# A change to a kernel

A Trainium2 kernel in raw Bass. Each change is traced through the code before it is run; then its result is given, and at the end why.

## The inputs

From the reference program:

~~~python
kernel_name = 'mk_sandwich_d1_jaxref_r8_c92947'
_drawn_inputs = setup_inputs
def setup_inputs(seed: int=0):
    np.random.seed(seed)
    _w = jnp.asarray
    def _L0_attn_setup():
        import jax, jax.numpy as jnp
        import numpy as np
        import math
        B, T, D = (4, 512, 256)
        H = 16
        HD = D // H
        L = 64
        K_TOP = 4
        key = jax.random.key(seed)
        ks = jax.random.split(key, 10)
        lim = 1.0 / math.sqrt(D)
        u = lambda k, shape: jax.random.uniform(k, shape, jnp.float32, -lim, lim)
        return {'hidden_states': jax.random.normal(ks[0], (B, T, D), jnp.float32), 'Wq': u(ks[1], (D, D)), 'bq': u(ks[2], (D,)), 'Wk': u(ks[3], (D, D)), 'bk': u(ks[4], (D,)), 'Wv': u(ks[5], (D, D)), 'bv': u(ks[6], (D,)), 'Wo': u(ks[7], (D, D)), 'bo': u(ks[8], (D,)), 'latent_keys': jax.random.normal(ks[9], (L, D), jnp.float32) * 0.1}
    _L0_attn_in = _L0_attn_setup()
    def _L0_ffn_setup():
        import jax, jax.numpy as jnp
        import numpy as np
        HIDDEN = 256
        INTER = 688
        LUT_SIZE = 16
        def _ghost_linear(x, idx, lut):
            w = lut[idx]
            return jnp.einsum('bsh,oh->bso', x, w)
        key = jax.random.key(seed)
        k_x, k_lut, k_g, k_u, k_d = jax.random.split(key, 5)
        x = jax.random.normal(k_x, (2, 512, HIDDEN), dtype=jnp.float32)
        lut = jax.random.normal(k_lut, (LUT_SIZE,), dtype=jnp.float32) * 0.02
        gate_idx = jax.random.randint(k_g, (INTER, HIDDEN), 0, LUT_SIZE, dtype=jnp.int32)
        up_idx = jax.random.randint(k_u, (INTER, HIDDEN), 0, LUT_SIZE, dtype=jnp.int32)
        down_idx = jax.random.randint(k_d, (HIDDEN, INTER), 0, LUT_SIZE, dtype=jnp.int32)
        return {'x': x, 'lut': lut, 'gate_idx': gate_idx, 'up_idx': up_idx, 'down_idx': down_idx}
    _L0_ffn_in = _L0_ffn_setup()
    _d = {'L0_attn_hidden_states': _L0_attn_in['hidden_states'], 'L0_attn_Wq': _L0_attn_in['Wq'], 'L0_attn_bq': _L0_attn_in['bq'], 'L0_attn_Wk': _L0_attn_in['Wk'], 'L0_attn_bk': _L0_attn_in['bk'], 'L0_attn_Wv': _L0_attn_in['Wv'], 'L0_attn_bv': _L0_attn_in['bv'], 'L0_attn_Wo': _L0_attn_in['Wo'], 'L0_attn_bo': _L0_attn_in['bo'], 'L0_attn_latent_keys': _L0_attn_in['latent_keys'], 'L0_ffn_lut': _L0_ffn_in['lut'], 'L0_ffn_gate_idx': _L0_ffn_in['gate_idx'], 'L0_ffn_up_idx': _L0_ffn_in['up_idx'], 'L0_ffn_down_idx': _L0_ffn_in['down_idx']}
    _x0 = _d['L0_attn_hidden_states']
    _d['L0_attn_hidden_states'] = jax.random.normal(jax.random.fold_in(jax.random.key(seed), 1), (1, 2048, 256), dtype=_x0.dtype)
    del _x0
    return _d
def setup_inputs(seed=0):
    import zlib
    import numpy as np
    out = dict(_drawn_inputs(seed))
    spreads = {}
    factors = {'L0_attn_bq': 2.692}
    for name, (base, spread) in spreads.items():
        noise = np.random.default_rng([zlib.crc32(name.encode()), seed]).standard_normal(out[name].shape)
        drawn = base * np.exp(spread * noise) if base else spread * noise
        out[name] = jnp.asarray(drawn.astype(out[name].dtype))
    for name, factor in factors.items():
        out[name] = (out[name] * factor).astype(out[name].dtype)
    return out
~~~

## The kernel

This version passes the check below. Parts that the changes do not touch are left out, as marked.

~~~python
from contextlib import ExitStack
import concourse.bass as bass
from concourse import mybir
F32 = mybir.dt.float32
F32R = mybir.dt.float32r
I32 = mybir.dt.int32
ALU = mybir.AluOpType
ACT = mybir.ActivationFunctionType
AX_X = mybir.AxisListType.X
P = 128
T = 2048
D = 256
H = 16
# ... lines 14 to 17 left out
LUT = 16
EPS = 1e-5
KC = D // P
NT = 2
G = T // (NT * P)
GT = NT * P
HC = H // KC
J = H * L // P
LROW = L + K_TOP
FC = INTER // P
TAIL = INTER - FC * P
TU = 64
NC = FC + 1
GUW = FC * 2 * P + P
WALL = KC * GUW + NC * D
SENTINEL = 3.0e38
MARK = -3.0e38
PIECES = [(i * GUW // 4, GUW // 4) for i in range(4 * KC)] + [(KC * GUW + i * NC * D // 4, NC * D // 4) for i in range(4)]
PW = max(w for _, w in PIECES)
def build(nc, x_d, wq_d, bq_d, wv_d, bv_d, wo_d, bo_d, lat_d, latT_d, lut_d, gi_d, ui_d, di_d, out_d):
    ctx = ExitStack()
    with ctx:
        def sb(name, shape, dt=F32):
            return ctx.enter_context(nc.sbuf_tensor(name, shape, dt))
        def sem(name):
            return ctx.enter_context(nc.semaphore(name))
        x = sb("x", [P, G * NT, D])
        ident = sb("ident", [P, P])
# ... lines 46 to 52 left out
        whi = sb("whi", [P, 3, KC, D], F32R)
        wlo = sb("wlo", [P, 3, KC, D], F32R)
# ... lines 55 to 59 left out
        dn, y = late[:, 0:NT, :], late[:, NT:2 * NT, :]
        lb32 = late[:, :, :].rearrange("p (c t) d -> p c (t d)", c=KC)
        lbhi = sb("lbhi", [P, KC, HC * L], F32R)
        lblo = sb("lblo", [P, KC, HC * L], F32R)
        lw = sb("lw", [P, J, 2 * HD])
        lut = sb("lut", [P, LUT])
        dlut = sb("dlut", [P, LUT // 2])
        idx = sb("idx", [P, WALL], I32)
        bits = sb("bits", [P, 4, PW], I32)
        cand = sb("cand", [P, LUT // 2, PW])
        fhi = sb("fhi", [P, WALL], F32R)
        flo = sb("flo", [P, WALL], F32R)
# ... lines 72 to 78 left out
        xn = sb("xn", [P, NT, D])
        xThi = sb("xThi", [P, KC, GT], F32R)
        xTlo = sb("xTlo", [P, KC, GT], F32R)
        qhi = sb("qhi", [P, KC, GT], F32R)
        qlo = sb("qlo", [P, KC, GT], F32R)
        lg = [sb(f"lg{t}", [P, H, LROW]) for t in range(NT)]
        rep = [sb(f"rep{t}", [P, H, LROW]) for t in range(NT)]
        m8 = [sb(f"m8_{t}", [P, H, 8]) for t in range(NT)]
        e4 = [sb(f"e4_{t}", [P, H, K_TOP]) for t in range(NT)]
        w4 = [sb(f"w4_{t}", [P, H, K_TOP]) for t in range(NT)]
        s4 = [sb(f"s4_{t}", [P, H]) for t in range(NT)]
        r4 = [sb(f"r4_{t}", [P, H]) for t in range(NT)]
        pr = [sb(f"pr{t}", [P, H, L]) for t in range(NT)]
        mk = [sb(f"mk{t}", [P, H, L]) for t in range(NT)]
# ... lines 93 to 99 stand in the diff
        th = sb("th", [P, 2, GT])
        ga = sb("ga", [P, 2, GT])
        h32 = sb("h32", [P, 2, GT])
        hhi = sb("hhi", [P, NC, GT], F32R)
        hlo = sb("hlo", [P, NC, GT], F32R)
        LP = [ctx.enter_context(nc.psum_tensor(f"LP{t}", [P, H * L], F32)) for t in range(NT)]
        GU = [ctx.enter_context(nc.psum_tensor(f"GU{i}", [P, 2, GT], F32)) for i in range(2)]
        X = ctx.enter_context(nc.psum_tensor("X", [P, KC, GT], F32))
        Y = ctx.enter_context(nc.psum_tensor("Y", [P, NT, D], F32))
# ... lines 109 to 112 left out
        s_i = sem("indices_loaded")
# ... lines 114 to 117 left out
        s_dl = sem("lut_steps_made")
        s_bit = sem("index_bits_made")
        s_cand = sem("lut_candidates_made")
        s_sel = sem("lut_selected")
        s_sel_step = sem("lut_level_selected")
        s_fhi = sem("ffn_weights_hi_made")
        s_flo = sem("ffn_weights_lo_made")
# ... lines 125 to 130 left out
        s_xn = sem("xn_made")
        s_xT = sem("xT_in_psum")
        s_xThi = sem("xT_hi")
        s_xTlo = sem("xT_lo")
# ... lines 135 to 142 left out
        s_w4 = sem("top_exps")
        s_s4 = sem("top_sums")
        s_r4 = sem("top_reciprocals")
        s_sh = sem("logits_shifted")
        s_ex = sem("exps")
        s_mk = sem("masks")
        s_pr = sem("probs")
        s_pT = sem("pT_in_psum")
# ... lines 151 to 155 left out
        s_an = sem("attn_out_normed")
        s_x2 = sem("residual_made")
        s_rn = sem("residual_normed")
        s_rT = sem("rT_in_psum")
        s_rThi = sem("rT_hi")
        s_rTlo = sem("rT_lo")
# ... lines 162 to 165 left out
        s_hhi = sem("h_hi")
        s_hlo = sem("h_lo")
        s_dn = sem("down_in_psum")
        s_dnn = sem("down_normed")
        s_y = sem("out_made")
        s_out = sem("out_stored")
        N_LB = HC + 2
# ... lines 173 to 178 stand in the diff
            xg = x_d.rearrange("(g t p) d -> g p t d", p=P, t=NT)
            sp.dma_start(x[:, 0:NT, :], xg[0]).then_inc(s_x0, 16)
            sp.dma_start(w32[:, 0, :, :], wq_d.rearrange("(c p) n -> p c n", p=P)).then_inc(s_w, 16)
# ... lines 182 to 184 left out
            for h in range(HC):
                sp.dma_start(lb32[h * HD:(h + 1) * HD, :, h * L:(h + 1) * L],
                             latT_d.rearrange("(c h d) l -> h d c l", c=KC, h=HC)[h]).then_inc(s_lb, 16)
# ... lines 188 to 193 left out
            for g in range(1, G):
                sp.dma_start(x[:, g * NT:(g + 1) * NT, :], xg[g]).then_inc(s_xr, 16)
            def store(g):
                sp.wait_ge(s_y, g + 1)
                sp.dma_start(out_d[bass.ds(g * GT, GT), :].rearrange("(t p) d -> p t d", p=P), y[:, :, :])\
                  .then_inc(s_out, 16)
            with sp.Fori(0, G) as g:
                store(g)
            sp.wait_ge(s_out, 16 * (G + 1))
        @block.tensor
        def _(pe):
            def split3(out, lhs, rhs, first, last, skip=False):
                (lh, ll), (rh, rl) = lhs, rhs
# ... lines 207 to 218 stand in the diff
                    for c in range(KC):
                        last = split3(GU[0][:, m, :],
# ... lines 221 to 226 stand in the diff
                    for c in range(KC):
                        last = split3(LP[t][:, c * HC * L:(c + 1) * HC * L],
# ... lines 229 to 254 stand in the diff
                    for c in range(KC):
# ... lines 256 to 267 stand in the diff
                for f in range(NC):
                    if f >= 2:
                        pe.wait_ge(s_h, NC * g + f - 1)
                    if f < FC:
                        for u in range(2):
                            for c in range(KC):
                                at = c * GUW + (2 * f + u) * P
                                last = split3(GU[f % 2][:, u, :], [w[:, at:at + P] for w in (fhi, flo)],
                                              [w[:, c, :] for w in (rThi, rTlo)], c == 0, c == KC - 1)
                    else:
                        for c in range(KC):
                            at = c * GUW + 2 * FC * P
# ... lines 280 to 286 stand in the diff
                    pe.wait_ge(s_hlo, NC * g + f + 1)
                    at = KC * GUW + f * D
                    for t in range(NT):
                        last = split3(Y[:, t, :], [w[0:rows, f, t * P:(t + 1) * P] for w in (hhi, hlo)],
# ... lines 291 to 316 stand in the diff
            act.wait_ge(s_pad, 3)
            for c in range(KC):
                at = c * GUW
                pair = idx[:, at:at + 2 * FC * P].rearrange("p (f u n) -> p f u n", u=2, n=P)
                for u, src in ((0, gi_d), (1, ui_d)):
                    rows = src[c * P:(c + 1) * P, :]
                    act.dma_start(pair[:, :, u, :], rows[:, 0:FC * P].rearrange("p (f n) -> p f n", n=P))\
                       .then_inc(s_i, 16)
                    act.dma_start(idx[:, at + 2 * FC * P + u * TU:at + 2 * FC * P + u * TU + TAIL],
                                  rows[:, FC * P:INTER]).then_inc(s_i, 16)
            at = KC * GUW
# ... lines 328 to 346 stand in the diff
                    last = act.activation(qhi[:, m, :], GU[0][:, m, :], ACT.Identity, bias=bqv[:, 0, m:m + 1])
# ... lines 348 to 355 stand in the diff
                act.wait_ge(s_sh, NT * g + t + 1)
                act.activation(pr[t][:, :, :], pr[t][:, :, :], ACT.Exp, scale=HD ** -0.5).then_inc(s_ex, 1)
            def top_exps(g, t):
                act.wait_ge(s_e4, NT * g + t + 1)
                act.activation(w4[t][:, :, :], e4[t][:, :, :], ACT.Exp, scale=HD ** -0.5).then_inc(s_w4, 1)
            def probs_turned(g, t):
                act.wait_ge(s_pT, NT * g + t + 1)
                act.activation(pT[:, :, t * P:(t + 1) * P], LP[t][:, :].rearrange("p (j n) -> p j n", n=P), ACT.Copy)\
                   .then_inc(s_pTs, 1)
            def attn(g):
                act.wait_ge(s_a, g + 1)
                for m in range(KC):
# ... lines 368 to 379 stand in the diff
                act.activation(th[0:rows, f % 2, :], GU[f % 2][0:rows, 0, :], ACT.Tanh, scale=0.5).then_inc(s_th, 1)
            def h_hi(g, f):
                rows = P if f < FC else TAIL
# ... lines 383 to 392 stand in the diff
            for i in range(3):
# ... lines 394 to 454 stand in the diff
                dve.memset(spare[:, :], 0.0)
            def stats(k, src, g):
                for t in range(NT):
                    last = dve.bn_stats(st[k][:, t, :], src(t))
                last.then_inc(s_st[k], 1)
                dve.wait_ge(s_st[k], g + 1)
                held()
                for t in range(NT):
# ... lines 463 to 476 stand in the diff
            def low(dst, src, hi, done):
# ... lines 478 to 484 stand in the diff
                dve.wait_ge(s_qhi, g + 1)
                for m in range(KC):
                    last = biased_low(qlo[:, m, :], GU[0][:, m, :], bqv[:, 0, m:m + 1], qhi[:, m, :])
                last.then_inc(s_qlo, 1)
            def attn(g):
                dve.wait_ge(s_ahi, g + 1)
                for m in range(KC):
                    last = biased_low(alo[:, m, :], X[:, m, :], bqv[:, 1, m:m + 1], ahi[:, m, :])
# ... lines 493 to 503 stand in the diff
                if b == H:
                    last.then_inc(s_top, 1)
            def mark(g, t, a=0, b=H):
                for h in range(a, b):
                    last = dve.match_replace(rep[t][:, h, :], m8[t][:, h, :], lg[t][:, h, :], MARK)
                if b == H:
                    last.then_inc(s_rep, 1)
            def shift_top(g, t):
                dve.wait_ge(s_top, NT * g + t + 1)
                dve.tensor_tensor(e4[t][:, :, :], m8[t][:, :, K_TOP:2 * K_TOP],
                                  m8[t][:, :, K_TOP:K_TOP + 1].broadcast_to([P, H, K_TOP]), ALU.subtract)\
                   .then_inc(s_e4, 1)
            def masks(g, t):
                dve.wait_ge(s_w4, NT * g + t + 1)
                dve.tensor_reduce(s4[t][:, :], w4[t][:, :, :], AX_X, ALU.add).then_inc(s_s4, 1)
                dve.wait_ge(s_s4, NT * g + t + 1)
# ... lines 520 to 526 stand in the diff
            def gate(g, f):
                rows, at, u = (P, 0, 1) if f < FC else (TAIL, TU, 0)
                dve.wait_ge(s_th, NC * g + f + 1)
                dve.scalar_tensor_tensor(ga[0:rows, f % 2, :], th[0:rows, f % 2, :], 1.0, GU[f % 2][0:rows, 0, :],
                                         ALU.add, ALU.mult).then_inc(s_ga, 1)
                dve.wait_ge(s_ga, NC * g + f + 1)
                if f >= 2:
                    dve.wait_ge(s_hhi, NC * g + f - 1)
                    dve.wait_ge(s_hlo, NC * g + f - 1)
                dve.tensor_tensor(h32[0:rows, f % 2, :], ga[0:rows, f % 2, :],
                                  GU[f % 2][at:at + rows, u, :], ALU.mult).then_inc(s_h, 1)
            dve.wait_ge(s_x0, 16)
            stats_x(0)
            dve.wait_ge(s_whi, 1)
            low(lblo[:, :, :], lb32[:, :, :], lbhi[:, :, :], s_wlo)
            for i in range(3):
                dve.wait_ge(s_whi, i + 2)
# ... lines 544 to 630 stand in the diff
            pool.memset(lw[:, :, :], 0.0).then_inc(s_pad, 1)
            for c in range(KC):
                pool.memset(idx[:, c * GUW + 2 * FC * P:(c + 1) * GUW], 0)
            pool.memset(idx[:, KC * GUW + FC * D:WALL], 0).then_inc(s_pad, 2)
# ... lines 635 to 640 left out
            pool.memset(ident[:, :], 0.0).then_inc(s_cst, 1)
            pool.wait_ge(s_cst, 1)
            pool.affine_select(out=ident[:, :], in_=ident[:, :], compare_op=ALU.not_equal, fill=1.0,
                               base=0, pattern=[[-1, P]], channel_multiplier=1).then_inc(s_cst, 1)
            pool.wait_ge(s_cst, 2)
            def rstds(k, g):
                pool.wait_ge(s_mv[k], g + 1)
                pool.tensor_tensor(ve[k][:, :], mv[k][:, :, 1], eps[:, :], ALU.add).then_inc(s_ve[k], 1)
                pool.wait_ge(s_ve[k], g + 1)
                pool.tensor_tensor(rstd[k][:, :], ve[k][:, :], half[:, :], ALU.pow).then_inc(s_rs[k], 1)
                pool.wait_ge(s_rs[k], g + 1)
# ... lines 652 to 664 stand in the diff
            def probs(g, t):
                pool.wait_ge(s_ex, NT * g + t + 1)
                pool.wait_ge(s_mk, NT * g + t + 1)
                pool.tensor_tensor(pr[t][:, :, :], pr[t][:, :, :], mk[t][:, :, :], ALU.mult).then_inc(s_pr, 1)
            def h_lo(g, f):
                rows = P if f < FC else TAIL
                pool.wait_ge(s_hhi, NC * g + f + 1)
                pool.tensor_tensor(hlo[0:rows, f, :], h32[0:rows, f % 2, :], hhi[0:rows, f, :].bitcast(F32),
                                   ALU.subtract).then_inc(s_hlo, 1)
# ... lines 674 to 711 stand in the diff
    from concourse.bass_utils import run_bass_kernel_spmd
    def a(name):
# ... lines 714 to 727 left out
    out = nc.dram_tensor("out", (T, D), F32, kind="ExternalOutput").ap()
    build(nc, *args, out)
    r = run_bass_kernel_spmd(nc, [arrays], core_ids=[0])
    return r.results[0]["out"].reshape(1, T, D)
~~~

## The check

Each version is built for the chip and then run in the instruction-level simulator with its race detector on. The run must end, and the outputs must be finite and agree with the reference within bounds. A version can fail by a data race, a semaphore race, a deadlock, NaN or inf, wrong values, a read of memory that it has not written, or a refusal by the build. The simulator fills memory that was never written with NaN and refuses most reads of bytes that still belong to an earlier tile.

## Change 1, to the kernel above

~~~diff
--- before.py
+++ after.py
@@ -93,7 +93,6 @@
         ahi = sb("ahi", [P, KC, GT], F32R)
         alo = sb("alo", [P, KC, GT], F32R)
         an = sb("an", [P, NT, D])
-        x2 = sb("x2", [P, NT, D])
         rn = sb("rn", [P, NT, D])
         rThi = sb("rThi", [P, KC, GT], F32R)
         rTlo = sb("rTlo", [P, KC, GT], F32R)
@@ -173,6 +172,10 @@
         def after(eng, s, value):
             if not isinstance(value, int) or value > 0:
                 eng.wait_ge(s, value)
+        def tile_of(buffer, g, t):
+            if isinstance(g, int):
+                return buffer[:, NT * g + t, :]
+            return buffer[:, bass.ds(NT * g + t, 1), :].rearrange("p a d -> p (a d)")
         block = ctx.enter_context(nc.Block())
         @block.sync
         def _(sp):
@@ -207,12 +210,18 @@
                 pe.matmul(out, lh, rh, start=first, stop=False, skip_group_check=skip)
                 pe.matmul(out, lh, rl, start=False, stop=False, skip_group_check=skip)
                 return pe.matmul(out, ll, rh, start=False, stop=last, skip_group_check=skip)
-            def front(g):
-                pe.wait_ge(s_xn, g + 1)
+            def turn(src, done):
                 for t in range(NT):
                     for c in range(KC):
-                        last = pe.transpose(X[:, c, t * P:(t + 1) * P], xn[:, t, c * P:(c + 1) * P], ident[:, :])
-                last.then_inc(s_xT, 1)
+                        last = pe.transpose(GU[1][:, c, t * P:(t + 1) * P], src[:, t, c * P:(c + 1) * P], ident[:, :])
+                last.then_inc(done, 1)
+            def turn_x(g):
+                pe.wait_ge(s_xn, g + 1)
+                turn(xn, s_xT)
+            def turn_residual(g):
+                pe.wait_ge(s_rn, g + 1)
+                turn(rn, s_rT)
+            def q(g):
                 pe.wait_ge(s_xThi, g + 1)
                 pe.wait_ge(s_xTlo, g + 1)
                 for m in range(KC):
@@ -221,6 +230,12 @@
                                       [w[:, 0, c, m * P:(m + 1) * P] for w in (whi, wlo)],
                                       [w[:, c, :] for w in (xThi, xTlo)], c == 0, c == KC - 1)
                 last.then_inc(s_q, 1)
+            def v(g):
+                for m in range(KC):
+                    for c in range(KC):
+                        split3(X[:, m, :], [w[:, 1, c, m * P:(m + 1) * P] for w in (whi, wlo)],
+                               [w[:, c, :] for w in (xThi, xTlo)], m == 0 and c == 0, False, skip=True)
+            def logits(g):
                 pe.wait_ge(s_qhi, g + 1)
                 pe.wait_ge(s_qlo, g + 1)
                 for t in range(NT):
@@ -229,26 +244,24 @@
                                       [w[:, c, t * P:(t + 1) * P] for w in (qhi, qlo)],
                                       [w[:, c, :] for w in (lbhi, lblo)], True, True)
                     last.then_inc(s_l, 1)
-            def attend(g):
-                for m in range(KC):
-                    for c in range(KC):
-                        split3(X[:, m, :], [w[:, 1, c, m * P:(m + 1) * P] for w in (whi, wlo)],
-                               [w[:, c, :] for w in (xThi, xTlo)], m == 0 and c == 0, False, skip=True)
+            def turn_probs(g):
                 for t in range(NT):
                     pe.wait_ge(s_pr, NT * g + t + 1)
                     for j in range(J):
                         last = pe.transpose(LP[t][:, j * P:(j + 1) * P],
                                             pr[t][:, 2 * j:2 * j + 2, :].rearrange("p h l -> p (h l)"), ident[:, :])
                     last.then_inc(s_pT, 1)
+            def weigh(g):
                 pe.wait_ge(s_pTs, NT * g + NT)
                 for j in range(J):
                     r, m = 32 * (j % 4), j // 4
                     last = pe.matmul(X[r:r + 2 * HD, m, :], lw[:, j, :], pT[:, j, :], start=False,
                                      stop=True, skip_group_check=True)
                 last.then_inc(s_a, 1)
+            def attn_out(g):
                 pe.wait_ge(s_ahi, g + 1)
                 pe.wait_ge(s_alo, g + 1)
-                after(pe, s_dnn, g)
+                after(pe, s_dnn, g - 1)
                 for t in range(NT):
                     pe.matmul(Y[:, t, :], ones[:, :], bohi[:, :], start=True, stop=False)
                     pe.matmul(Y[:, t, :], ones[:, :], bolo[:, :], start=False, stop=False)
@@ -256,12 +269,6 @@
                         last = split3(Y[:, t, :], [w[:, c, t * P:(t + 1) * P] for w in (ahi, alo)],
                                       [w[:, 2, c, :] for w in (whi, wlo)], False, c == KC - 1)
                 last.then_inc(s_o, 1)
-            def turn_residual(g):
-                pe.wait_ge(s_rn, g + 1)
-                for t in range(NT):
-                    for c in range(KC):
-                        last = pe.transpose(X[:, c, t * P:(t + 1) * P], rn[:, t, c * P:(c + 1) * P], ident[:, :])
-                last.then_inc(s_rT, 1)
             def gate_up(g):
                 pe.wait_ge(s_rThi, g + 1)
                 pe.wait_ge(s_rTlo, g + 1)
@@ -280,7 +287,9 @@
                             last = split3(GU[f % 2][:, 0, :], [w[:, at:at + P] for w in (fhi, flo)],
                                           [w[:, c, :] for w in (rThi, rTlo)], c == 0, c == KC - 1)
                     last.then_inc(s_gu, 1)
-            def down(g):
+            def down(g, after_attn):
+                if after_attn:
+                    pe.wait_ge(s_an, g + 2)
                 for f in range(NC):
                     rows = P if f < FC else TAIL
                     pe.wait_ge(s_hhi, NC * g + f + 1)
@@ -291,26 +300,39 @@
                                       [w[0:rows, at:at + D] for w in (fhi, flo)], f == 0 and t == 0, f == NC - 1,
                                       skip=True)
                 last.then_inc(s_dn, 1)
-            def body(g):
-                front(g + 1)
-                turn_residual(g)
-                gate_up(g)
-                down(g)
-                attend(g + 1)
+            def body(g, ffn=True, attn=True, front=True):
+                if attn:
+                    turn_probs(g + 1)
+                if front:
+                    turn_x(g + 2)
+                if attn:
+                    weigh(g + 1)
+                if front:
+                    q(g + 2)
+                if attn:
+                    attn_out(g + 1)
+                if front:
+                    logits(g + 2)
+                if ffn:
+                    turn_residual(g)
+                if front:
+                    v(g + 2)
+                if ffn:
+                    gate_up(g)
+                    down(g, attn)
             pe.wait_ge(s_cst, 2)
             pe.wait_ge(s_whi, 5)
             pe.wait_ge(s_wlo, 5)
             pe.wait_ge(s_lb, 16 * N_LB)
-            front(0)
-            attend(0)
+            body(-2, ffn=False, attn=False)
+            body(-1, ffn=False)
             pe.wait_ge(s_fhi, len(PIECES))
             pe.wait_ge(s_flo, len(PIECES))
-            with pe.Fori(0, G - 2) as g:
+            body(0)
+            with pe.Fori(1, G - 2) as g:
                 body(g)
-            body(G - 2)
-            turn_residual(G - 1)
-            gate_up(G - 1)
-            down(G - 1)
+            body(G - 2, front=False)
+            body(G - 1, attn=False, front=False)
         @block.scalar
         def _(act):
             act.dma_start(lut[:, :], lut_d.rearrange("(a n) -> a n", a=1).broadcast_to([P, LUT])).then_inc(s_i, 16)
@@ -328,19 +350,17 @@
             act.dma_start(idx[:, at:at + FC * D].rearrange("p (f n) -> p f n", n=D),
                           di_d[0:FC * P, :].rearrange("(f p) n -> p f n", p=P)).then_inc(s_i, 16)
             act.dma_start(idx[0:TAIL, at + FC * D:at + NC * D], di_d[FC * P:INTER, :]).then_inc(s_i, 16)
-            def apply(k, dst, src, g, done, tiles):
+            def apply(k, dst, src, g, done):
                 act.wait_ge(s_nb[k], g + 1)
                 for t in range(NT):
                     last = act.activation(dst[:, t, :], src(t), ACT.Identity, bias=nb[k][:, t:t + 1],
                                           scale=rstd[k][:, t:t + 1])
                 last.then_inc(done, 1)
             def norm_x(g):
-                after(act, s_xT, g)
-                apply("x", xn, lambda t: x[:, NT * g + t, :] if isinstance(g, int)
-                      else x[:, bass.ds(NT * g + t, 1), :].rearrange("p a d -> p (a d)"), g, s_xn, None)
+                apply("x", xn, lambda t: tile_of(x, g, t), g, s_xn)
             def xT(g):
                 act.wait_ge(s_xT, g + 1)
-                act.activation(xThi[:, :, :], X[:, :, :], ACT.Copy).then_inc(s_xThi, 1)
+                act.activation(xThi[:, :, :], GU[1][:, :, :], ACT.Copy).then_inc(s_xThi, 1)
             def q(g):
                 act.wait_ge(s_q, g + 1)
                 for m in range(KC):
@@ -348,8 +368,6 @@
                 last.then_inc(s_qhi, 1)
             def logits(g, t):
                 act.wait_ge(s_l, NT * g + t + 1)
-                after(act, s_mk, NT * (g - 1) + t + 1)
-                after(act, s_sh, NT * (g - 1) + t + 1)
                 act.activation(lg[t][:, :, 0:L], LP[t][:, :].rearrange("p (h l) -> p h l", l=L), ACT.Copy)\
                    .then_inc(s_lg, 1)
             def exps(g, t):
@@ -368,12 +386,12 @@
                     last = act.activation(ahi[:, m, :], X[:, m, :], ACT.Identity, bias=bqv[:, 1, m:m + 1])
                 last.then_inc(s_ahi, 1)
             def norm_attn(g):
-                apply("a", an, lambda t: Y[:, t, :], g, s_an, None)
+                apply("a", an, lambda t: Y[:, t, :], g, s_an)
             def norm_residual(g):
-                apply("r", rn, lambda t: x2[:, t, :], g, s_rn, None)
+                apply("r", rn, lambda t: tile_of(x, g, t), g, s_rn)
             def rT(g):
                 act.wait_ge(s_rT, g + 1)
-                act.activation(rThi[:, :, :], X[:, :, :], ACT.Copy).then_inc(s_rThi, 1)
+                act.activation(rThi[:, :, :], GU[1][:, :, :], ACT.Copy).then_inc(s_rThi, 1)
             def tanh(g, f):
                 rows = P if f < FC else TAIL
                 act.wait_ge(s_gu, NC * g + f + 1)
@@ -383,10 +401,7 @@
                 act.wait_ge(s_h, NC * g + f + 1)
                 act.activation(hhi[0:rows, f, :], h32[0:rows, f % 2, :], ACT.Copy).then_inc(s_hhi, 1)
             def norm_down(g):
-                apply("d", dn, lambda t: Y[:, t, :], g, s_dnn, None)
-            def front_part(g):
-                xT(g)
-                q(g)
+                apply("d", dn, lambda t: Y[:, t, :], g, s_dnn)
             act.wait_ge(s_w, 16 * 6)
             act.wait_ge(s_lb, 16 * N_LB)
             act.activation(lbhi[:, :, :], lb32[:, :, :], ACT.Copy).then_inc(s_whi, 1)
@@ -394,61 +409,71 @@
                 act.activation(whi[:, i, :, :], w32[:, i, :, :], ACT.Copy).then_inc(s_whi, 1)
             act.activation(bohi[:, :], bo32[:, :], ACT.Copy).then_inc(s_whi, 1)
             norm_x(0)
-            xT(0)
-            q(0)
-            logits(0, 0)
-            logits(0, 1)
-            exps(0, 0)
-            top_exps(0, 0)
-            exps(0, 1)
-            top_exps(0, 1)
-            norm_x(1)
-            probs_turned(0, 0)
-            probs_turned(0, 1)
-            attn(0)
-            for i, (a, w) in enumerate(PIECES):
-                act.wait_ge(s_bit, i + 1)
-                for j in range(LUT // 2):
-                    last = act.activation(cand[:, j, 0:w], bits[:, 0, 0:w], ACT.Identity,
-                                          bias=lut[:, 2 * j:2 * j + 1], scale=dlut[:, j:j + 1])
-                last.then_inc(s_cand, 1)
-                act.wait_ge(s_sel, i + 1)
-                act.activation(fhi[:, a:a + w], cand[:, 0, 0:w], ACT.Copy, scale=1.0 if a < KC * GUW else 0.5)\
-                   .then_inc(s_fhi, 1)
-            def body(g, front=True, ahead=True):
-                if front:
-                    xT(g + 1)
-                norm_attn(g)
-                if front:
-                    q(g + 1)
-                    logits(g + 1, 0)
-                norm_residual(g)
-                if front:
-                    logits(g + 1, 1)
-                rT(g)
-                if front:
-                    top_exps(g + 1, 0)
-                    exps(g + 1, 0)
-                tanh(g, 0)
-                for f in range(1, NC):
-                    tanh(g, f)
-                    h_hi(g, f - 1)
-                    if front and f == 3:
-                        top_exps(g + 1, 1)
-                        exps(g + 1, 1)
-                h_hi(g, NC - 1)
-                if ahead:
-                    norm_x(g + 2)
-                if front:
+            def ffn_weights(pieces):
+                for i in pieces:
+                    a, w = PIECES[i]
+                    act.wait_ge(s_bit, i + 1)
+                    for j in range(LUT // 2):
+                        last = act.activation(cand[:, j, 0:w], bits[:, 0, 0:w], ACT.Identity,
+                                              bias=lut[:, 2 * j:2 * j + 1], scale=dlut[:, j:j + 1])
+                    last.then_inc(s_cand, 1)
+                    act.wait_ge(s_sel, i + 1)
+                    act.activation(fhi[:, a:a + w], cand[:, 0, 0:w], ACT.Copy, scale=1.0 if a < KC * GUW else 0.5)\
+                       .then_inc(s_fhi, 1)
+            def body(g, ffn=True, attn_=True, front=True, ahead=True):
+                if attn_:
                     probs_turned(g + 1, 0)
                     probs_turned(g + 1, 1)
-                norm_down(g)
-                if front:
+                if front:
+                    xT(g + 2)
+                if attn_:
                     attn(g + 1)
-            with act.Fori(0, G - 2) as g:
+                if front:
+                    q(g + 2)
+                if ffn and not front:
+                    rT(g)
+                if attn_:
+                    norm_attn(g + 1)
+                if front:
+                    logits(g + 2, 0)
+                    logits(g + 2, 1)
+                if ffn and front:
+                    rT(g)
+                if front and not ffn:
+                    top_exps(g + 2, 0)
+                    exps(g + 2, 0)
+                    top_exps(g + 2, 1)
+                    exps(g + 2, 1)
+                if ffn:
+                    tanh(g, 0)
+                    for f in range(1, NC):
+                        tanh(g, f)
+                        if front and f == 1:
+                            top_exps(g + 2, 0)
+                            exps(g + 2, 0)
+                        h_hi(g, f - 1)
+                        if attn_ and f == 2:
+                            norm_residual(g + 1)
+                        if front and f == 3:
+                            top_exps(g + 2, 1)
+                            exps(g + 2, 1)
+                    h_hi(g, NC - 1)
+                elif attn_:
+                    norm_residual(g + 1)
+                if ahead:
+                    norm_x(g + 3)
+                if ffn:
+                    norm_down(g)
+            body(-2, ffn=False, attn_=False)
+            ffn_weights(range(0, len(PIECES) // 2))
+            body(-1, ffn=False)
+            ffn_weights(range(len(PIECES) // 2, len(PIECES)))
+            body(0)
+            with act.Fori(1, G - 3) as g:
                 body(g)
-            body(G - 2, ahead=False)
-            body(G - 1, front=False, ahead=False)
+            body(G - 3, ahead=False)
+            body(G - 2, front=False, ahead=False)
+            body(G - 1, attn_=False, front=False, ahead=False)
         @block.vector
         def _(dve):
             def held():
@@ -463,14 +488,13 @@
                     last = dve.bn_aggr(mv[k][:, t, :], st[k][:, t, :])
                 last.then_inc(s_mv[k], 1)
             def stats_x(g):
-                stats("x", lambda t: x[:, NT * g + t, :] if isinstance(g, int)
-                      else x[:, bass.ds(NT * g + t, 1), :].rearrange("p a d -> p (a d)"), g)
+                stats("x", lambda t: tile_of(x, g, t), g)
             def stats_attn(g):
                 dve.wait_ge(s_o, g + 1)
                 stats("a", lambda t: Y[:, t, :], g)
             def stats_residual(g):
                 dve.wait_ge(s_x2, g + 1)
-                stats("r", lambda t: x2[:, t, :], g)
+                stats("r", lambda t: tile_of(x, g, t), g)
             def stats_down(g):
                 dve.wait_ge(s_dn, g + 1)
                 stats("d", lambda t: Y[:, t, :], g)
@@ -478,7 +502,7 @@
                 return dve.tensor_tensor(dst, src, hi.bitcast(F32), ALU.subtract).then_inc(done, 1)
             def xT(g):
                 dve.wait_ge(s_xThi, g + 1)
-                low(xTlo[:, :, :], X[:, :, :], xThi[:, :, :], s_xTlo)
+                low(xTlo[:, :, :], GU[1][:, :, :], xThi[:, :, :], s_xTlo)
             def biased_low(dst, src, bias, hi):
                 return dve.scalar_tensor_tensor(dst, src, bias, hi.bitcast(F32), ALU.add, ALU.subtract)
             def q(g):
@@ -493,11 +517,10 @@
                 last.then_inc(s_alo, 1)
             def rT(g):
                 dve.wait_ge(s_rThi, g + 1)
-                low(rTlo[:, :, :], X[:, :, :], rThi[:, :, :], s_rTlo)
+                low(rTlo[:, :, :], GU[1][:, :, :], rThi[:, :, :], s_rTlo)
             def top(g, t, a=0, b=H):
                 if a == 0:
                     dve.wait_ge(s_lg, NT * g + t + 1)
-                    after(dve, s_sh, NT * (g - 1) + t + 1)
                     held()
                 for h in range(a, b):
                     last = dve.max(m8[t][:, h, :], lg[t][:, h, :])
@@ -520,7 +543,6 @@
                 dve.reciprocal(r4[t][:, :], s4[t][:, :]).then_inc(s_r4, 1)
                 dve.wait_ge(s_r4, NT * g + t + 1)
                 dve.wait_ge(s_rep, NT * g + t + 1)
-                after(dve, s_pr, NT * (g - 1) + t + 1)
                 dve.scalar_tensor_tensor(mk[t][:, :, :], rep[t][:, :, 0:L], MARK,
                                          r4[t][:, :].rearrange("p (h a) -> p h a", a=1).broadcast_to([P, H, L]),
                                          ALU.is_equal, ALU.mult).then_inc(s_mk, 1)
@@ -544,87 +566,96 @@
                 low(wlo[:, i, :, :], w32[:, i, :, :], whi[:, i, :, :], s_wlo)
             dve.wait_ge(s_whi, 5)
             low(bolo[:, :], bo32[:, :], bohi[:, :], s_wlo)
-            xT(0)
-            q(0)
-            top(0, 0)
-            shift_top(0, 0)
-            mark(0, 0)
-            masks(0, 0)
-            top(0, 1)
-            shift_top(0, 1)
-            mark(0, 1)
-            masks(0, 1)
+            pairs = lut[:, :].rearrange("p (j e) -> p j e", e=2)
+            def ffn_weights(pieces):
+                if pieces[0] == 0:
+                    dve.wait_ge(s_i, 16 * (3 + 4 * KC))
+                    dve.tensor_tensor(dlut[:, :], pairs[:, :, 1], pairs[:, :, 0], ALU.subtract).then_inc(s_dl, 1)
+                    dve.wait_ge(s_dl, 1)
+                for i in pieces:
+                    a, w = PIECES[i]
+                    if i:
+                        dve.wait_ge(s_fhi, i)
+                    for b in range(4):
+                        last = dve.tensor_scalar(bits[:, b, 0:w], idx[:, a:a + w], 1 << b, None, ALU.bitwise_and)
+                    last.then_inc(s_bit, 1)
+                    dve.wait_ge(s_bit, i + 1)
+                    dve.wait_ge(s_cand, i + 1)
+                    for b in range(1, 4):
+                        step = 1 << (b - 1)
+                        for j in range(0, LUT // 2, 2 * step):
+                            last = dve.copy_predicated(cand[:, j, 0:w], bits[:, b, 0:w], cand[:, j + step, 0:w])
+                        if b < 3:
+                            last.then_inc(s_sel_step, 1)
+                            dve.wait_ge(s_sel_step, 2 * i + b)
+                    last.then_inc(s_sel, 1)
+                    dve.wait_ge(s_sel, i + 1)
+                    dve.wait_ge(s_fhi, i + 1)
+                    dve.scalar_tensor_tensor(flo[:, a:a + w], cand[:, 0, 0:w], 1.0 if a < KC * GUW else 0.5,
+                                             fhi[:, a:a + w].bitcast(F32), ALU.mult, ALU.subtract).then_inc(s_flo, 1)
+                    dve.wait_ge(s_flo, i + 1)
+            def body(g, ffn=True, attn_=True, front=True, ahead=True):
+                if front:
+                    xT(g + 2)
+                if attn_:
+                    attn(g + 1)
+                if front:
+                    q(g + 2)
+                if ffn and not front:
+                    rT(g)
+                if attn_:
+                    stats_attn(g + 1)
+                if front:
+                    top(g + 2, 0)
+                    shift_top(g + 2, 0)
+                if ffn and front:
+                    rT(g)
+                if front:
+                    mark(g + 2, 0)
+                if attn_ and front:
+                    stats_residual(g + 1)
+                if front:
+                    masks(g + 2, 0)
+                if ffn:
+                    gate(g, 0)
+                if front:
+                    top(g + 2, 1, 0, HC)
+                if ffn:
+                    gate(g, 1)
+                if attn_ and not front:
+                    stats_residual(g + 1)
+                if front:
+                    top(g + 2, 1, HC, H)
+                    shift_top(g + 2, 1)
+                if ffn:
+                    gate(g, 2)
+                if front:
+                    mark(g + 2, 1, 0, HC)
+                if ffn:
+                    gate(g, 3)
+                if front:
+                    mark(g + 2, 1, HC, H)
+                if ffn:
+                    gate(g, 4)
+                if front:
+                    masks(g + 2, 1)
+                if ffn:
+                    gate(g, 5)
+                if ahead:
+                    stats_x(g + 3)
+                if ffn:
+                    stats_down(g)
             dve.wait_ge(s_xr, 16 * (G - 1))
-            stats_x(1)
-            attn(0)
-            dve.wait_ge(s_i, 16 * (3 + 4 * KC))
-            pairs = lut[:, :].rearrange("p (j e) -> p j e", e=2)
-            dve.tensor_tensor(dlut[:, :], pairs[:, :, 1], pairs[:, :, 0], ALU.subtract).then_inc(s_dl, 1)
-            n_sel = 0
-            for i, (a, w) in enumerate(PIECES):
-                if i:
-                    dve.wait_ge(s_fhi, i)
-                dve.wait_ge(s_sel, i) if i else None
-                for b in range(4):
-                    last = dve.tensor_scalar(bits[:, b, 0:w], idx[:, a:a + w], 1 << b, None, ALU.bitwise_and)
-                if i == 0:
-                    dve.wait_ge(s_dl, 1)
-                last.then_inc(s_bit, 1)
-                dve.wait_ge(s_bit, i + 1)
-                dve.wait_ge(s_cand, i + 1)
-                for b in range(1, 4):
-                    step = 1 << (b - 1)
-                    for j in range(0, LUT // 2, 2 * step):
-                        last = dve.copy_predicated(cand[:, j, 0:w], bits[:, b, 0:w], cand[:, j + step, 0:w])
-                        n_sel += 1
-                    if b < 3:
-                        last.then_inc(s_sel_step, 1)
-                        dve.wait_ge(s_sel_step, 2 * i + b)
-                last.then_inc(s_sel, 1)
-                dve.wait_ge(s_sel, i + 1)
-                dve.wait_ge(s_fhi, i + 1)
-                dve.scalar_tensor_tensor(flo[:, a:a + w], cand[:, 0, 0:w], 1.0 if a < KC * GUW else 0.5,
-                                         fhi[:, a:a + w].bitcast(F32), ALU.mult, ALU.subtract).then_inc(s_flo, 1)
-                dve.wait_ge(s_flo, i + 1)
-            def body(g, front=True, ahead=True):
-                if front:
-                    xT(g + 1)
-                stats_attn(g)
-                if front:
-                    q(g + 1)
-                    top(g + 1, 0)
-                    shift_top(g + 1, 0)
-                stats_residual(g)
-                if front:
-                    mark(g + 1, 0)
-                rT(g)
-                if front:
-                    masks(g + 1, 0)
-                    top(g + 1, 1, 0, HC)
-                gate(g, 0)
-                if front:
-                    top(g + 1, 1, HC, H)
-                    shift_top(g + 1, 1)
-                gate(g, 1)
-                if front:
-                    mark(g + 1, 1, 0, HC)
-                gate(g, 2)
-                if front:
-                    mark(g + 1, 1, HC, H)
-                gate(g, 3)
-                if front:
-                    masks(g + 1, 1)
-                gate(g, 4)
-                gate(g, 5)
-                if ahead:
-                    stats_x(g + 2)
-                stats_down(g)
-                if front:
-                    attn(g + 1)
-            with dve.Fori(0, G - 2) as g:
+            body(-2, ffn=False, attn_=False)
+            ffn_weights(range(0, len(PIECES) // 2))
+            body(-1, ffn=False)
+            ffn_weights(range(len(PIECES) // 2, len(PIECES)))
+            body(0)
+            with dve.Fori(1, G - 3) as g:
                 body(g)
-            body(G - 2, ahead=False)
-            body(G - 1, front=False, ahead=False)
+            body(G - 3, ahead=False)
+            body(G - 2, front=False, ahead=False)
+            body(G - 1, attn_=False, front=False, ahead=False)
         @block.gpsimd
         def _(pool):
             pool.memset(lb32[:, :, :], 0.0)
@@ -652,13 +683,13 @@
                 pool.tensor_tensor(mr[k][:, :], mv[k][:, :, 0], rstd[k][:, :], ALU.mult).then_inc(s_mr[k], 1)
                 pool.wait_ge(s_mr[k], g + 1)
                 pool.tensor_tensor(nb[k][:, :], mr[k][:, :], minus[:, :], ALU.mult).then_inc(s_nb[k], 1)
+            def rows_of(g):
+                return x[:, NT * g:NT * g + NT, :] if isinstance(g, int) else x[:, bass.ds(NT * g, NT), :]
             def residual(g):
                 pool.wait_ge(s_an, g + 1)
-                src = x[:, NT * g:NT * g + NT, :] if isinstance(g, int) else x[:, bass.ds(NT * g, NT), :]
-                pool.tensor_tensor(x2[:, :, :], an[:, :, :], src, ALU.add).then_inc(s_x2, 1)
+                pool.tensor_tensor(rows_of(g), an[:, :, :], rows_of(g), ALU.add).then_inc(s_x2, 1)
             def shift(g, t):
                 pool.wait_ge(s_top, NT * g + t + 1)
-                after(pool, s_pT, NT * (g - 1) + t + 1)
                 pool.tensor_tensor(pr[t][:, :, :], lg[t][:, :, 0:L],
                                    m8[t][:, :, K_TOP:K_TOP + 1].broadcast_to([P, H, L]), ALU.subtract)\
                     .then_inc(s_sh, 1)
@@ -674,38 +705,41 @@
             def output(g):
                 pool.wait_ge(s_dnn, g + 1)
                 pool.wait_ge(s_out, 16 * (g + 1))
-                pool.tensor_tensor(y[:, :, :], dn[:, :, :], x2[:, :, :], ALU.add).then_inc(s_y, 1)
+                pool.tensor_tensor(y[:, :, :], dn[:, :, :], rows_of(g), ALU.add).then_inc(s_y, 1)
+            def body(g, ffn=True, attn=True, front=True, ahead=True):
+                if attn:
+                    rstds("a", g + 1)
+                    residual(g + 1)
+                if front:
+                    shift(g + 2, 0)
+                if attn:
+                    rstds("r", g + 1)
+                if front:
+                    probs(g + 2, 0)
+                if ffn:
+                    h_lo(g, 0)
+                    h_lo(g, 1)
+                if front:
+                    shift(g + 2, 1)
+                if ffn:
+                    for f in range(2, NC):
+                        h_lo(g, f)
+                if front:
+                    probs(g + 2, 1)
+                if ahead:
+                    rstds("x", g + 3)
+                if ffn:
+                    rstds("d", g)
+                    output(g)
             rstds("x", 0)
-            shift(0, 0)
-            probs(0, 0)
-            shift(0, 1)
-            probs(0, 1)
-            rstds("x", 1)
-            def body(g, front=True, ahead=True):
-                rstds("a", g)
-                residual(g)
-                rstds("r", g)
-                if front:
-                    shift(g + 1, 0)
-                    probs(g + 1, 0)
-                h_lo(g, 0)
-                h_lo(g, 1)
-                if front:
-                    shift(g + 1, 1)
-                h_lo(g, 2)
-                h_lo(g, 3)
-                if front:
-                    probs(g + 1, 1)
-                h_lo(g, 4)
-                h_lo(g, 5)
-                if ahead:
-                    rstds("x", g + 2)
-                rstds("d", g)
-                output(g)
-            with pool.Fori(0, G - 2) as g:
+            body(-2, ffn=False, attn=False)
+            body(-1, ffn=False)
+            body(0)
+            with pool.Fori(1, G - 3) as g:
                 body(g)
-            body(G - 2, ahead=False)
-            body(G - 1, front=False, ahead=False)
+            body(G - 3, ahead=False)
+            body(G - 2, front=False, ahead=False)
+            body(G - 1, attn=False, front=False, ahead=False)
 def kernel(**inputs):
     import numpy as np
     import concourse.bacc as bacc
~~~

### Trace

1. Diff inventory.
- `x2` is removed and `tile_of` added (slices of `x`).
- PE: transposes move from X to GU[1]. Functions split into `turn_probs`, `turn_x`, `weigh`, `q`, `attn_out`, `logits`, `turn_residual`, `v`, `gate_up` and `down`. The `s_dnn` threshold becomes g-1, and `down` may wait on `s_an`.
- ACT: `after` waits on `s_xT`, `s_mk`, `s_sh` go. The order is new, and weight pieces run in two halves.
- DVE: waits on `s_sh` and `s_pr` go; sources and order are new.
- Pool: the residual is written into `x`, the `s_pT` wait goes, and the order is new.

2. Trips, with G=8 and NC=6. PE runs -2, -1, 0, the loop 1..5, then 6 and 7. ACT, DVE and Pool run -2, -1, 0, the loop 1..4, then 5 (`ahead=False`), 6 and 7. The front covers groups 0..7 in trips -2..5, attention covers 0..7 in trips -1..6, and the FFN covers 0..7 in trips 0..7. `norm_x` makes 0 at the start and then 1..7 in trips -2..4. All four engines agree.

3. GU[1] now has three users. `turn_x(g+2)` follows `down(g-1)`, which waited for `s_hlo` up to NC*g, hence for `gate(g-1,5)`, the last reader. `turn_residual(g)` comes after `q(g+2)`, which waited for `s_xThi` and `s_xTlo` at g+3, so both xT readers have ended. `gate_up` waits for `s_rThi` and `s_rTlo` before f=1 writes GU[1]. In trip 6 without a front, the previous reader is `gate(5,5)`, closed by `down(5)`. ACT reads first and DVE waits on `s_xThi` or `s_rThi`, so the two never share the bank at once.

4. GU[0]: `q(g+2)` is read by ACT and then DVE, and `logits(g+2)` waits for `s_qhi` and `s_qlo` before `gate_up(g)` f=0 overwrites. The reverse direction closes through `down(g-1)`.

5. X: `v(g+2)` opens with the start flag at m=0, c=0. It clears the bank once, and m=1 then overwrites. Does anything touch X before `weigh(g+2)` in the next trip? No: transposes now use GU[1], so the bits and partial sums survive. `v(g+2)` overwrites attention g+1 only after `attn_out(g+1)` waited for `s_ahi` and `s_alo` at g+2. `xThi` is read by `v(g+2)`; the next ACT write waits on `s_xT` from a later transpose, and the Trainium skill's TensorE page says matmuls complete in program order.

6. Y is the suspicious bank.
- `attn_out(0)`, `attn_out(1)`: both skip the `s_dnn` wait (values -1 and 0), and no `down` stands between them. Could `attn_out(1)` overwrite Y while `norm_attn(0)` reads? It waits for `s_ahi` at 2. ACT `attn(1)` stands after `norm_attn(0)` in ACT's strict FIFO, and `norm_attn(0)` waited on `s_nb`, behind the DVE statistics. Ordered.
- Trip 1: `attn_out(2)` waits `s_dnn>=1`, which is `down(0)` normed. Correct threshold.
- `down(g)` waits `s_an>=g+2`, so `norm_attn(g+1)` is done.
- Trip 7: `down(7, False)` has neither wait, and Y was last written by `down(6)`. `gate_up(7)` waits `s_rThi>=8`; ACT `rT(7)` comes after `norm_down(6)`, itself behind `stats_down(6)`. Ordered.

7. Removed waits around lg, pr, m8 and mk. `logits(g+2,t)` on ACT waits `s_l`. PE raises it after `turn_probs(g+1)` waited `s_pr` for both tiles. `s_pr` follows `s_ex` (thus `s_sh`) and `s_mk` (thus `s_rep`), so shift, top and mark of g+1 have finished reading lg and m8. The write of pr by `shift(g+2,t)` waits `s_top`, behind `s_lg`, behind `s_l`, behind the transposes that read pr. The write of mk sits behind `s_w4`, `s_e4` and `s_lg`, so the Pool read is past. The removed `s_xT` wait is replaced by ACT's own `xT(g+2)` before `norm_x(g+3)`; for `norm_x(1)`, `xT(0)` precedes it.

8. LP: `logits(g+2)` overwrites turned probabilities only after `weigh(g+1)` waited `s_pTs` at NT*(g+2). pT is rewritten by ACT after `s_pT`, which PE raises after the previous `weigh`.

9. In-place `x`. `residual(g+1)` reads and writes the same rows elementwise after `s_an>=g+2`. Of the old readers, `norm_x(g+1)` lies before `norm_attn(g+1)` on ACT, and `stats_x(g+1)` on DVE lies before `norm_x(g+1)`, which waits for `s_nb`. `stats_residual` waits `s_x2`; `norm_residual` waits `s_nb["r"]`. `output(g)` reads rows g, written a trip earlier and behind `s_dnn`. The loads close through the DVE wait on `s_xr` before trip -2. The operand is SBUF F32 on Pool, and dynamic slices of `x` were already used there as input.

10. Small buffers. `rn` for g+1 is written at f=2 after `rT(g)` waited `s_rT>=g+1`, so the transpose has read it. `nb["r"]` is rewritten after `residual` of the next group waited `s_an`, later on ACT than `norm_residual`. `nb["x"]` and `mv["x"]` are rewritten behind DVE `stats_x(g+3)`, which follows DVE `xT(g+2)`, a successor of `norm_x(g+2)`. `mv["a"]` for group 1 is behind `s_o` at 2, behind `s_ahi` at 2. `mv["d"]` for group 7 is behind `s_dn` at 8, which the chain of step 6 covers.

11. Deadlock, middle trip. DVE `masks(g+2,0)` precedes `gate(g,0)` and needs ACT's `top_exps`, which stands after `tanh(g,1)`. That needs `gate_up` f=0 and f=1 only; f<2 has no `s_h` wait, and `rT(g)` is already passed on DVE. `exps(g+2,0)` needs `shift(g+2,0)`, before Pool's `rstds("r")`. `norm_residual(g+1)` at f=2 needs `stats_residual(g+1)`, which DVE ran before masks. `exps(g+2,1)` at f=3 needs Pool `shift(g+2,1)`, behind `h_lo` 0 and 1, whose `s_hhi` came at f=1 and f=2. `gate(g,4)` needs `s_hlo` at NC*g+3, the Pool instruction after that shift. It advances.

12. Deadlock at the edges. Trip 6: DVE runs `gate` 0, 1, then `stats_residual(7)`; Pool's `rstds("r",7)` precedes `h_lo(6,0)`, needed only by `gate(6,2)`. ACT meets `norm_residual(7)` after `h_hi(6,1)`. No cycle. Trip -1: ACT `norm_attn(0)` needs `attn_out(0)`, which stands after PE `q(1)`, with `xT(1)` and `attn(0)` already done. It advances.

13. Weight halves: pieces 0..5 and 6..11. `s_bit`, `s_cand`, `s_sel`, `s_fhi` use absolute i, and `s_sel_step` waits 2i+b. The lost `s_sel` wait was repeated at the end of each previous piece. `dlut` is waited before the first `s_bit`. PE awaits all 12 before trip 0.

14. Same-engine reads on DVE keep their waits: `s_top` before `e4`, `s_rep` before mk, `s_s4`, `s_r4`. The body of `held` is partly left out, and its calls are unchanged. SBUF shrinks, and all `apply` calls match the new signature.

15. Weighing: no fault was found. The riskiest new access is the write of Y by `down(7)` without its own wait, closed by `pe.wait_ge(s_rThi, g + 1)` in `gate_up`. Next is `attn_out(1)`, closed by `s_ahi`. What remains is risk in builder handling of more dynamic slices. The forecast is a pass.

Verdict before the run: it passes the check (chance of passing: 88 in 100).

### Result

The version passed the check.

## Why change 1 passed

A near version deadlocked:

~~~text
DeadlockException: Deadlock detected!
simulate(): machine quiescent with 54 timeline(s) still parked — deadlock:
  core 0 I-1236: parked on SemWait { wait: SyncWait { sync_type: semaphore, id: 174, ant_name: Some("h_made"), wait_mode: sem_ge_imm, wait_value: Some(1), wait_reg: None }, receive_overhead_ns: 8 }
  core 0 I-2067: parked on SemWait { wait: SyncWait { sync_type: semaphore, id: 152, ant_name: Some("top_exps"), wait_mode: sem_ge_imm, wait_value: Some(5), wait_reg: None }, receive_overhead_ns: 7 }
[cut]
~~~

From that version to this one:

~~~diff
--- before.py
+++ after.py
@@ -449,8 +449,8 @@
                     for f in range(1, NC):
                         tanh(g, f)
-                        h_hi(g, f - 1)
                         if front and f == 1:
                             top_exps(g + 2, 0)
                             exps(g + 2, 0)
+                        h_hi(g, f - 1)
                         if attn_ and f == 2:
                             norm_residual(g + 1)
~~~

The fragile place is the order on ACT and DVE within a trip. DVE runs `masks(g + 2, 0)` before `gate(g, 0)`, and `masks` waits `dve.wait_ge(s_w4, NT * g + t + 1)`; for group 2, tile 0 that is 5. ACT raises it in `top_exps(g + 2, 0)`. In this version that call stands before `h_hi(g, f - 1)` at `f == 1`, after `tanh(g, 1)`, so it needs no gate of the current trip.

The near version put `h_hi(g, f - 1)` first. In trip 0, `h_hi(0, 0)` waits for `s_h` at 1, which only `gate(0, 0)` raises. DVE is still in front of that gate, in `masks(2, 0)`, waiting for the `top_exps` that stands behind `h_hi` on ACT: a cycle.

The message fits. I-2067 waits on `top_exps` for 5, a wait found only in `masks`. I-1236 waits on `h_made` for 1. It is likely `h_hi(0, 0)`, but PE's wait in `gate_up(0)` at f=2 has the same value, and no engine is printed.

The rule comes from the code, and the message confirms the deadlock: each engine's stream waits in program order, so an increment must not stand behind a wait that depends on it. The simulator pass says nothing about the chip, which is not run.

The trace in hindsight. The forecast was right. Step 11 decided it: it places `top_exps` after `tanh(g,1)` and shows that `gate_up` f=0 and f=1 need no `s_h`. It does not spell out that `h_hi(g, 0)` must come later, which is what the near run shows.

Step 12 is false in "`h_lo(6,0)`, needed only by `gate(6,2)`": `down(6)` on PE also waits for it, with `pe.wait_ge(s_hlo, NC * g + f + 1)`, value 37 at f=0. The conclusion stands, since `down(6)` follows `gate_up(6)`.

Step 14 is false in "The body of `held` is partly left out": the body is the single line `dve.memset(spare[:, :], 0.0)`, printed directly before `def stats`, and only the declaration of `spare` is not shown. The step's conclusion stands, since the calls to `held` are unchanged. The result settles, for the simulator, the doubt over dynamic slices of `x`.

To carry over. When a software pipeline interleaves stages of different groups on several in-order engines, check for each wait that the increment it needs does not stand, on its own engine, behind a wait that the first engine satisfies only later.
